# A change to a kernel

A Trainium2 kernel in raw Bass. Each change is traced through the code before it is run; then its result is given, and at the end why.

## The inputs

From the reference program:

~~~python
kernel_name = 'mk_vit_tower_d1_tok_img1024_r4_a5115e'
~~~

The reference program's inputs, by name, type and shape:

~~~text
x: float32 [64, 3, 96, 96]
L0_tok_W: float32 [256, 768]
L0_tok_b: float32 [256]
L0_attn_wq: float32 [256, 256]
L0_attn_bq: float32 [256]
L0_attn_wk: float32 [256, 256]
L0_attn_bk: float32 [256]
L0_attn_wv: float32 [256, 256]
L0_attn_bv: float32 [256]
L0_attn_wo: float32 [256, 256]
L0_attn_bo: float32 [256]
L0_attn_gamma: float32 [256]
L0_attn_beta: float32 [256]
L0_ffn_gate_w: float32 [256, 8]
L0_ffn_w1: float32 [8, 256, 1024]
L0_ffn_w2: float32 [8, 1024, 256]
~~~

## The kernel

This version passes the check below. Parts that the changes do not touch are left out, as marked.

~~~python
from contextlib import ExitStack
import numpy as np
import concourse.bass as bass
from concourse import mybir
F32 = mybir.dt.float32
F32R = mybir.dt.float32r
ALU = mybir.AluOpType
ACT = mybir.ActivationFunctionType
AX = mybir.AxisListType.X
P = 128
B, C, IMG, PATCH = 64, 3, 96, 16
G = IMG // PATCH
N = G * G
# ... lines 14 to 17 left out
E, CAP = 8, 2 * N // 8
HID = 1024
KH = HID // P
UB = 6
UT = UB * N
NU = -(-B // UB)
LASTB = B - (NU - 1) * UB
TT = 3 * N
T = NU * UT
SLOTS = B * CAP
PSLOTS = NU * UB * CAP
# ... lines 29 to 54 left out
def over_units(eng, body, units=NU):
# ... lines 56 to 63 left out
def last_unit(i):
    return isinstance(i, int) and i == NU - 1
def build(nc, x, tok_w, tok_b, wq, bq, wk, bk, wv, bv, wo, bo, gamma, beta, gate_w, w1, w2, masks, out):
# ... lines 67 to 72 left out
    spt_d = dram("spt_scratch", [NU * 2, TT, 2 * TT])
# ... lines 74 to 78 left out
    with top:
# ... lines 80 to 91 left out
        gate_s = sb(top, "gate_s", [P, KD, E])
        nh = sb(top, "nh", [TT, 2])
        hb = sb(top, "hb", [TT, 2 * NU, D])
        x1b = sb(top, "x1b", [TT, 2 * NU, D])
# ... lines 96 to 100 left out
        def two(ap):
# ... lines 102 to 116 left out
        with ExitStack() as ctx, nc.allow_non_contiguous_dma(reason="bias columns"):
# ... lines 118 to 122 left out
            pT = sb(ctx, "pT", [P, KF, UT])
            hTs = sb(ctx, "hTs", [P, KD, UT])
            x1s = sb(ctx, "x1s", [TT, 2, D])
            x1Ts = sb(ctx, "x1Ts", [P, KD, UT])
            qs = sb(ctx, "qs", [P, KD, UT])
            ks = sb(ctx, "ks", [P, KD, UT])
# ... lines 129 to 134 left out
            with nc.Block() as block:
                @block.sync
                def _(sp):
                    def load_x(i, par):
                        nb = LASTB if isinstance(i, int) and i == NU - 1 else UB
# ... lines 140 to 152 left out
                    def store(j):
# ... lines 154 to 156 left out
                        sp.dma_start(v_d[bass.ds(j * UT, UT), :].rearrange("(u t) e -> t u e", u=2), vs[:]).then_inc(s_vst, 16)
                        sp.dma_start(qT_d.rearrange("(h p) t -> p h t", p=P)[:, :, bass.ds(j * UT, UT)], qs[:]).then_inc(s_qkst, 16)
                        sp.dma_start(kT_d.rearrange("(h p) t -> p h t", p=P)[:, :, bass.ds(j * UT, UT)], ks[:]).then_inc(s_qkst, 16)
                    def body(i, par, uses):
                        sp.wait_ge(s_xr, (i + 1) * C)
                        if not (isinstance(i, int) and i >= NU - 2):
                            load_x(i + 2, par)
                        if not (isinstance(i, int) and i == 0):
                            store(i - 1)
                    over_units(sp, body)
                    store(NU - 1)
                    sp.wait_ge(s_qkst, 32 * NU)
                    sp.wait_ge(s_vst, 16 * NU)
                @block.gpsimd
                def _(pool):
# ... lines 172 to 174 left out
                    def body(i, par, uses):
# ... lines 176 to 178 left out
                        nc.gpsimd.tensor_tensor(x1b[:, bass.ds(i * 2, 2), :], x1s[:], two(bo_bc), ALU.add).then_inc(s_x1b, 1)
                    over_units(pool, body)
                @block.tensor
                def _(pe):
# ... lines 183 to 189 left out
                    def patches(i, par, uses):
# ... lines 191 to 193 left out
                        for k in range(KF):
                            for g in range(G):
                                o = (k % 2) * UT + g * UB * G
# ... lines 197 to 200 left out
                    def turn_normed(j):
                        pe.wait_ge(s_x1, j + 1)
                        pe.wait_ge(s_vc, j)
                        for h in range(KD):
                            for u in range(2):
                                last = nc.tensor.transpose(x1T_ps[:, h * UT + u * TT:h * UT + (u + 1) * TT],
                                                           x1s[:, u, h * P:(h + 1) * P], ident[0:TT, 0:TT])
                        last.then_inc(s_x1T, 1)
                    def project(j):
                        pe.wait_ge(s_x1Tc, j + 1)
                        for u in range(2):
                            for k in range(KD):
                                last = nc.tensor.matmul(v_ps[0:TT, u * D:(u + 1) * D], x1Ts[:, k, u * TT:(u + 1) * TT],
                                                        wv_s[:, k, :], start=(k == 0), stop=(k == KD - 1))
                        last.then_inc(s_v, 1)
                        pe.wait_ge(s_qkc, j * 4)
                        for w, ps in ((wq_s, q_ps), (wk_s, k_ps)):
                            for h in range(KD):
                                for k in range(KD):
                                    last = nc.tensor.matmul(ps[:, h * UT:(h + 1) * UT], w[:, k, h * P:(h + 1) * P],
                                                            x1Ts[:, k, :], start=(k == 0), stop=(k == KD - 1))
                            last.then_inc(s_qk, 1)
                    def body(i, par, uses):
                        lag = not (isinstance(i, int) and i == 0)
                        pe.wait_ge(s_pTc, (i + 1) * 3)
                        for h in range(KD):
                            for k in range(KF):
                                last = nc.tensor.matmul(hT_ps[:, h * UT:(h + 1) * UT], wT[:, k, h * P:(h + 1) * P],
# ... lines 229 to 232 left out
                        if not last_unit(i):
                            patches(i + 1, 1 - par, uses + par)
# ... lines 235 to 242 left out
                        if lag:
                            project(i - 1)
# ... lines 245 to 247 left out
                    turn_normed(NU - 1)
                    project(NU - 1)
                @block.scalar
                def _(act):
# ... lines 252 to 255 left out
                    def patches(i):
                        for k in range(3):
                            act.wait_ge(s_pT, i * KF + 2 * k + 2)
                            src = bank[k][:, 0:2 * UT].rearrange("p (k g r) -> p k g r", k=2, g=G)
# ... lines 260 to 263 left out
                    def copy_normed(j):
                        act.wait_ge(s_x1T, j + 1)
                        nc.scalar.activation(x1Ts[:], x1T_ps[:, 0:2 * UT].rearrange("p (k t) -> p k t", k=2),
                                             ACT.Copy).then_inc(s_x1Tc, 1)
                    def queries_keys(j):
                        act.wait_ge(s_qkst, j * 32)
                        for n, (dst, ps, scale) in enumerate(((qs, q_ps, HD ** -0.5), (ks, k_ps, 1.0))):
                            act.wait_ge(s_qk, j * 2 + n + 1)
                            for h in range(KD):
                                nc.scalar.activation(dst[:, h, :], ps[:, h * UT:(h + 1) * UT], ACT.Identity,
                                                     bias=colb[:, n + 1, h:h + 1], scale=scale).then_inc(s_qkc, 1)
                    def body(i, par, uses):
                        lag = not (isinstance(i, int) and i == 0)
                        act.wait_ge(s_hT, i + 1)
                        for h in range(KD):
                            nc.scalar.activation(hTs[:, h, :], hT_ps[:, h * UT:(h + 1) * UT], ACT.Identity,
# ... lines 280 to 290 left out
                    copy_normed(NU - 1)
                    queries_keys(NU - 1)
                @block.vector
                def _(dve):
                    def regroup(i, par, uses):
                        dve.wait_ge(s_x[par], uses * 16 * C)
# ... lines 297 to 303 left out
                    def copy_values(j):
                        dve.wait_ge(s_v, j + 1)
                        dve.wait_ge(s_vst, j * 16)
                        nc.vector.tensor_tensor(vs[:], v_ps[0:TT, :].rearrange("p (u e) -> p u e", u=2), two(bv_bc),
                                                ALU.add).then_inc(s_vc, 1)
                    def body(i, par, uses):
                        if not last_unit(i):
                            regroup(i + 1, 1 - par, uses + par)
# ... lines 312 to 314 left out
                        nc.vector.tensor_tensor(hb[:, bass.ds(i * 2, 2), :], h_ps[0:TT, :].rearrange("p (u e) -> p u e", u=2),
                                                two(be_bc), ALU.add).then_inc(s_hb, 1)
# ... lines 317 to 322 left out
                        if not (isinstance(i, int) and i == 0):
# ... lines 324 to 331 left out
                    copy_values(NU - 1)
# ... lines 333 to 339 left out
        with ExitStack() as ctx:
# ... lines 341 to 354 left out
            def item(i, par, m):
                if m < AI:
                    return i, par, m
                return None if isinstance(i, int) and i == AU - 1 else (i + 1, 1 - par, m - AI)
            with nc.Block() as block:
                @block.sync
                def _(sp):
# ... lines 362 to 370 left out
                    def body(i, par, uses):
                        if not (isinstance(i, int) and i >= AU - 2):
# ... lines 373 to 384 left out
                def _(pool):
# ... lines 386 to 406 left out
                    def body(i, par, uses):
                        if not (isinstance(i, int) and i == AU - 1):
# ... lines 409 to 411 left out
                        if not (isinstance(i, int) and i >= AU - 2):
# ... lines 413 to 417 left out
                def _(dve):
                    def order(i, par, uses):
                        dve.wait_ge(s_q_in[par], uses * 2 * AB * 16)
# ... lines 421 to 423 left out
                        if not (isinstance(i, int) and i < 2):
# ... lines 425 to 427 left out
                    def subtract_max(i, par, m):
# ... lines 429 to 433 left out
                        if not (isinstance(n, int) and n < 2):
# ... lines 435 to 437 left out
                    def context(i, par, m, uses):
# ... lines 439 to 443 left out
                        if m == 0:
                            dve.wait_ge(s_cst[par], (uses - 1) * CST + 16 * (1 - par))
                        nc.vector.tensor_tensor(cs[par][:, m], pv[:, :, 0:HD], rc[b][:].unsqueeze(2).to_broadcast([P, AB, HD]),
                                                ALU.mult).then_inc(s_ctx, 1)
                    def body(i, par, uses):
                        for m in range(AI):
# ... lines 450 to 452 left out
                            context(i, par, m, uses)
                            if m == 0 and not (isinstance(i, int) and i == AU - 1):
                                order(i + 1, 1 - par, uses + par)
# ... lines 456 to 468 left out
                def _(act):
# ... lines 470 to 472 left out
                    def copy_turned(i, par, m):
                        n = i * AI + m
                        act.wait_ge(s_T, n + 1)
                        if not (isinstance(n, int) and n < 2):
                            act.wait_ge(s_PV, n - 1)
                        nc.scalar.activation(pT[m % 2][:], PT[m % 2][0:TT, 0:3 * P], ACT.Copy).then_inc(s_Tc, 1)
                    def body(i, par, uses):
# ... lines 480 to 490 left out
                def _(pe):
                    def scores(i, par, m):
# ... lines 493 to 497 left out
                        if not (isinstance(n, int) and n < 2):
# ... lines 499 to 502 left out
                                                    Kbd[par][:, g].rearrange("p s k -> p (s k)"), start=True, stop=True)
                        last.then_inc(s_S, 1)
                    def turn(i, par, m):
                        n, b = i * AI + m, m % 2
                        pe.wait_ge(s_exp, n + 1)
                        if not (isinstance(n, int) and n < 2):
                            pe.wait_ge(s_Tc, n - 1)
                        for c in range(3):
                            last = nc.tensor.transpose(PT[b][0:width[c], c * P:(c + 1) * P],
                                                       pr[b][:, c * TT:c * TT + width[c]], ident)
                        last.then_inc(s_T, 1)
                    def values(i, par, m):
                        n, b = i * AI + m, m % 2
                        pe.wait_ge(s_Tc, n + 1)
                        if not (isinstance(n, int) and n < 2):
                            pe.wait_ge(s_ctx, n - 1)
                        for h in range(2):
                            for c in range(3):
                                w, k = width[c], width[c] // N * (HD + 1)
                                last = nc.tensor.matmul(PV[b][64 * h:64 * h + N, 51 * c:51 * c + k],
                                                        pT[b][0:w, c * P + 64 * h:c * P + 64 * h + N],
                                                        vb[par][0:w, c, 2 * m + h].rearrange("p s d -> p (s d)")[:, 0:k],
                                                        start=True, stop=True)
                        last.then_inc(s_PV, 1)
                    def body(i, par, uses):
                        for m in range(AI):
                            nxt, nxt2 = item(i, par, m + 1), item(i, par, m + 2)
                            if nxt2:
                                scores(*nxt2)
                            if nxt:
                                turn(*nxt)
                            if m == 0:
                                pe.wait_ge(s_v_in[par], uses * AB * 16)
                            values(i, par, m)
                    pe.wait_ge(s_zb, 6)
                    scores(0, 0, 0)
                    scores(0, 0, 1)
                    turn(0, 0, 0)
                    over_units(pe, body, AU)
        s_c_in = [sem("ctx_in0"), sem("ctx_in1")]
        names = ("c_turned c_copied o_done r_done r_bn r_ag r_ve r_rs n1_done h2_done h2_bn h2_ag h2_ve h2_rs h2_nm x2_done "
                 "x2T_done x2T_copied g_done g_max g_sub g_exp g_sum g_rec p_done X_done Bp_done gt_done eq_done "
                 "eqL_done cnt_done rank_done S_done SP_done xin_done xin_copied SPT_done SPT_copied SPT_stored").split()
        S = {n: sem(n) for n in names}
        s_w1, s_w2 = sem("w1_in"), sem("w2_in")
        s_zy, s_low = sem("xin_zeroed"), sem("low_bf16")
        BF16 = mybir.dt.bfloat16
        xinT = sb(top, "xinT", [P, KD, E, PSLOTS])
        w1s = sb(top, "w1s", [P, KD, HID])
        w2s = sb(top, "w2s", [P, KH, D])
        with ExitStack() as ctx:
            cN = [sb(ctx, f"cN{k}", [TT, 2, D]) for k in range(2)]
            cT = [sb(ctx, f"cT{k}", [P, KD, UT]) for k in range(2)]
            r = sb(ctx, "r", [TT, 2, D])
            n1 = sb(ctx, "n1", [TT, 2, D])
            x2 = [sb(ctx, f"x2_{k}", [TT, 2, D]) for k in range(2)]
            x2T = sb(ctx, "x2T", [P, KD, UT])
            stA, stB = sb(ctx, "stA", [TT, 2, 6]), sb(ctx, "stB", [TT, 2, 6])
            mvA, mvB = sb(ctx, "mvA", [TT, 2, 2]), sb(ctx, "mvB", [TT, 2, 2])
            rsA, rsB = sb(ctx, "rsA", [TT, 2]), sb(ctx, "rsB", [TT, 2])
            veA, veB = sb(ctx, "veA", [TT, 2]), sb(ctx, "veB", [TT, 2])
            nm = sb(ctx, "nm", [TT, 2])
            gm = sb(ctx, "gm", [TT, 2])
            gs = sb(ctx, "gs", [TT, 2])
            gr = sb(ctx, "gr", [TT, 2])
            ge = sb(ctx, "ge", [TT, 2, E])
            pr = [sb(ctx, f"pr{k}", [TT, 2, E]) for k in range(2)]
            X = sb(ctx, "X", [TT, 2, E, N])
            gt, eq = (ctx.enter_context(nc.sbuf_tensor(n, [TT, 2, E, N], BF16)) for n in ("gt", "eq"))
            lowb = ctx.enter_context(nc.sbuf_tensor("lowb", [TT, E, N], BF16))
            rank = sb(ctx, "rank", [TT, 2, E])
            Sm = sb(ctx, "Sm", [TT, 2, E, TS])
# ... lines 575 to 581 stand in the diff
                over_units(eng, body)
                body(NU, NU % 2, NU // 2 + 1)
                body(NU + 1, (NU + 1) % 2, (NU + 1) // 2 + 1)
            with nc.Block() as block:
                def halves(ap):
                    return ap.rearrange("p (u e) -> p u e", u=2)
                @block.sync
                def _(sp):
                    def load(i, par):
                        src = c_d[bass.ds(i * UT, UT), :].rearrange("(u t) e -> t u e", u=2)
                        sp.dma_start(cN[par][:], src).then_inc(s_c_in[par], 16)
                    load(0, 0)
                    load(1, 1)
                    sp.dma_start(w1s[:], w1[0].rearrange("(k p) n -> p k n", p=P)).then_inc(s_w1, 16)
                    sp.dma_start(w2s[:], w2[0].rearrange("(k p) n -> p k n", p=P)).then_inc(s_w2, 16)
                    def store(i):
                        sp.wait_ge(S["SPT_copied"], i + 1)
                        sp.dma_start(spt_d[bass.ds(i * 2, 2)].rearrange("u p n -> p u n"), SPTs[:]).then_inc(S["SPT_stored"], 16)
                    def body(i, par, uses):
                        if not (isinstance(i, int) and i >= NU - 2):
                            sp.wait_ge(S["c_turned"], i + 1)
                            load(i + 2, par)
                        if stages(i)[2]:
                            store(i - 2)
                    over_stages(sp, body)
                    sp.wait_ge(S["SPT_stored"], NU * 16)
                @block.gpsimd
                def _(pool):
                    i36 = mk[0:TT, M_I36:M_I36 + N].unsqueeze(1).to_broadcast([TT, E, N])
                    def norms(i):
# ... lines 612 to 617 stand in the diff
                        pool.wait_ge(S["Bp_done"], j * 2)
                        for u in range(2):
                            nc.gpsimd.tensor_tensor(X[:, u], pr[par][:, u, :].unsqueeze(2).to_broadcast([TT, E, N]), i36,
                                                    ALU.mult).then_inc(S["X_done"], 1)
                    def weighted_slots(j, par):
                        pool.wait_ge(S["SPT_done"], j)
                        for u in range(2):
                            pool.wait_ge(S["S_done"], j * 2 + u + 1)
                            nc.gpsimd.tensor_tensor(SP[:, u], Sm[:, u], pr[par][:, u, :].unsqueeze(2).to_broadcast([TT, E, TS]),
                                                    ALU.mult).then_inc(S["SP_done"], 1)
                    def body(i, par, uses):
# ... lines 629 to 638 stand in the diff
                    def stats(i, src, st, mv, ve, name):
                        for u in range(2):
                            nc.vector.bn_stats(st[:, u, :], src[:, u, :]).then_inc(S[name + "_bn"], 1)
                        dve.wait_ge(S[name + "_bn"], (i + 1) * 2)
                        part_waits(dve)
                        for u in range(2):
                            nc.vector.bn_aggr(mv[:, u, :], st[:, u, :]).then_inc(S[name + "_ag"], 1)
                        dve.wait_ge(S[name + "_ag"], (i + 1) * 2)
                        nc.vector.tensor_scalar(ve[:], mv[:, :, 1], LN_EPS, None, ALU.add).then_inc(S[name + "_ve"], 1)
                    def residual(i):
                        dve.wait_ge(S["o_done"], i + 1)
                        nc.vector.tensor_tensor(r[:], halves(o_ps[0:TT, :]), x1b[:, bass.ds(i * 2, 2), :], ALU.add).then_inc(S["r_done"], 1)
                        dve.wait_ge(S["r_done"], i + 1)
                        stats(i, r, stA, mvA, veA, "r")
                        for u in range(2):
                            nc.vector.scalar_tensor_tensor(out=n1[:, u, :], in0=r[:, u, :], scalar=mvA[:, u, 0:1], in1=ga_bc,
                                                           op0=ALU.subtract, op1=ALU.mult).then_inc(S["n1_done"], 1)
                    def stream(i):
                        dve.wait_ge(S["r_rs"], i + 1)
                        dve.wait_ge(S["n1_done"], (i + 1) * 2)
                        for u in range(2):
                            hu = hb[:, bass.ds(i * 2 + u, 1), :].squeeze(1)
                            nc.vector.scalar_tensor_tensor(out=hu, in0=n1[:, u, :], scalar=rsA[:, u:u + 1], in1=hu,
                                                           op0=ALU.mult, op1=ALU.add).then_inc(S["h2_done"], 1)
                        dve.wait_ge(S["h2_done"], (i + 1) * 2)
                        part_waits(dve)
# ... lines 665 to 670 stand in the diff
                    def gate_max(j):
                        dve.wait_ge(S["g_done"], j + 1)
                        nc.vector.tensor_reduce(gm[:], gps, AX, ALU.max).then_inc(S["g_max"], 1)
                        dve.wait_ge(S["g_max"], j + 1)
                        nc.vector.tensor_tensor(ge[:], gps, gm[:].unsqueeze(2).to_broadcast([TT, 2, E]),
                                                ALU.subtract).then_inc(S["g_sub"], 1)
                    def gate_probs(j, par):
                        dve.wait_ge(S["g_exp"], j + 1)
                        nc.vector.tensor_reduce(gs[:], ge[:], AX, ALU.add).then_inc(S["g_sum"], 1)
                        dve.wait_ge(S["g_sum"], j + 1)
                        nc.vector.reciprocal(gr[:], gs[:]).then_inc(S["g_rec"], 1)
                        dve.wait_ge(S["g_rec"], j + 1)
                        if not (isinstance(j, int) and j < 2):
                            dve.wait_ge(S["SP_done"], (j - 1) * 2)
                        nc.vector.tensor_tensor(pr[par][:], ge[:], gr[:].unsqueeze(2).to_broadcast([TT, 2, E]),
                                                ALU.mult).then_inc(S["p_done"], 1)
                    def compare(j, par):
                        for u in range(2):
                            dve.wait_ge(S["Bp_done"], j * 2 + u + 1)
                            bp = B_ps[u][0:TT, 0:E * N].rearrange("p (e t) -> p e t", e=E)
                            own = pr[par][:, u, :].unsqueeze(2).to_broadcast([TT, E, N])
                            nc.vector.tensor_tensor(eq[:, u], bp, own, ALU.is_equal).then_inc(S["eq_done"], 1)
                            nc.vector.tensor_tensor(gt[:, u], bp, own, ALU.is_gt).then_inc(S["gt_done"], 1)
                    def count(j):
                        for u in range(2):
                            dve.wait_ge(S["eq_done"], j * 2 + u + 1)
                            nc.vector.tensor_tensor(eq[:, u], eq[:, u], lowb[:], ALU.mult).then_inc(S["eqL_done"], 1)
                        for u in range(2):
                            dve.wait_ge(S["gt_done"], j * 2 + u + 1)
                            dve.wait_ge(S["eqL_done"], j * 2 + u + 1)
                            nc.vector.tensor_tensor(gt[:, u], gt[:, u], eq[:, u], ALU.add).then_inc(S["cnt_done"], 1)
                    def slots(j):
                        for u in range(2):
                            dve.wait_ge(S["cnt_done"], j * 2 + u + 1)
                            nc.vector.tensor_reduce(rank[:, u, :], gt[:, u], AX, ALU.add).then_inc(S["rank_done"], 1)
                        iota = mk[0:TT, M_IOTA:M_IOTA + TS].unsqueeze(1).to_broadcast([TT, E, TS])
                        dve.wait_ge(S["xin_done"], j * 2)
                        dve.wait_ge(S["SP_done"], j * 2)
                        for u in range(2):
                            dve.wait_ge(S["rank_done"], j * 2 + u + 1)
                            nc.vector.tensor_tensor(Sm[:, u], rank[:, u, :].unsqueeze(2).to_broadcast([TT, E, TS]), iota,
                                                    ALU.is_equal).then_inc(S["S_done"], 1)
                    def body(i, par, uses):
# ... lines 714 to 733 stand in the diff
                    over_stages(dve, body)
                @block.scalar
                def _(act):
                    def gate_exp(j):
                        act.wait_ge(S["g_sub"], j + 1)
                        nc.scalar.activation(ge[:], ge[:], ACT.Exp).then_inc(S["g_exp"], 1)
                    def norm(i, par):
                        act.wait_ge(S["h2_nm"], i + 1)
                        if not (isinstance(i, int) and i < 2):
                            act.wait_ge(S["xin_done"], (i - 1) * 2)
                        for u in range(2):
                            last = nc.scalar.activation(x2[par][:, u, :], hb[:, bass.ds(i * 2 + u, 1), :].squeeze(1), ACT.Identity,
                                                        bias=nm[:, u:u + 1], scale=rsB[:, u:u + 1])
                        last.then_inc(S["x2_done"], 1)
                    def gathered(j):
                        for u in range(2):
                            act.wait_ge(S["xin_done"], j * 2 + u + 1)
                            for h in range(KD):
                                last = nc.scalar.activation(xinT[:, h, :, bass.ds((j * 2 + u) * TS, TS)],
                                                            xin_ps[u][:, h * E * TS:(h + 1) * E * TS].rearrange("p (e s) -> p e s", e=E),
                                                            ACT.Copy)
                            last.then_inc(S["xin_copied"], 1)
                        act.wait_ge(S["SPT_done"], j + 1)
                        act.wait_ge(S["SPT_stored"], j * 16)
                        nc.scalar.activation(SPTs[:], spt_ps[0:TT, 0:4 * TT].rearrange("p (u n) -> p u n", u=2),
                                             ACT.Copy).then_inc(S["SPT_copied"], 1)
                    def copy_context(i, par):
                        act.wait_ge(S["c_turned"], i + 1)
                        if not (isinstance(i, int) and i < 2):
                            act.wait_ge(S["o_done"], i - 1)
                        nc.scalar.activation(cT[par][:], cT_ps[:, 0:2 * UT].rearrange("p (k t) -> p k t", k=2),
                                             ACT.Copy).then_inc(S["c_copied"], 1)
                    def body(i, par, uses):
                        here, one, two = stages(i)
                        if not (isinstance(i, int) and i >= NU - 2):
# ... lines 769 to 778 stand in the diff
                    copy_context(0, 0)
                    copy_context(1, 1)
                    act.wait_ge(s_zy, 1)
                    over_stages(act, body)
                @block.tensor
                def _(pe):
# ... lines 785 to 790 stand in the diff
                                                           cN[par][:, u, h * P:(h + 1) * P], ident[0:TT, 0:TT])
                        last.then_inc(S["c_turned"], 1)
                    def project(i, par, uses):
                        pe.wait_ge(S["c_copied"], i + 1)
                        pe.wait_ge(S["r_done"], i)
                        for u in range(2):
                            for k in range(KD):
                                last = nc.tensor.matmul(o_ps[0:TT, u * D:(u + 1) * D], cT[par][:, k, u * TT:(u + 1) * TT],
                                                        wo_s[:, k, :], start=(k == 0), stop=(k == KD - 1))
                        last.then_inc(S["o_done"], 1)
# ... lines 801 to 808 stand in the diff
                                                        gate_s[:, k, :], start=(k == 0), stop=(k == KD - 1))
# ... lines 810 to 816 stand in the diff
                                             X[:, u].rearrange("p e t -> p (e t)"), start=True, stop=True).then_inc(S["Bp_done"], 1)
                    def gather(j, par):
                        pe.wait_ge(S["xin_copied"], j * 2)
                        for u in range(2):
                            pe.wait_ge(S["S_done"], j * 2 + u + 1)
                            for h in range(KD):
# ... lines 823 to 828 stand in the diff
                            for q in range(2):
                                last = nc.tensor.transpose(spt_ps[0:TT, (2 * u + q) * TT:(2 * u + q + 1) * TT],
                                                           SP[:, u, 4 * q:4 * q + 4, :].rearrange("p e s -> p (e s)"),
                                                           ident[0:TT, 0:TT])
# ... lines 833 to 848 stand in the diff
                            for h in range(KD):
                                for u in range(2):
                                    last = nc.tensor.transpose(x2T_ps[:, h * UT + u * TT:h * UT + (u + 1) * TT],
                                                               x2[par][:, u, h * P:(h + 1) * P], ident[0:TT, 0:TT])
                            last.then_inc(S["x2T_done"], 1)
                    turn_context(0, 0, 1)
                    turn_context(1, 1, 1)
                    project(0, 0, 1)
                    over_stages(pe, body)
        s_l1, s_gelu, s_y, s_yc = sem("l1_done"), sem("gelu_done"), sem("y_done"), sem("y_copied")
        s_w1h, s_w1l, s_w2h, s_w2l = sem("w1_hi"), sem("w1_lo"), sem("w2_hi"), sem("w2_lo")
        s_xh, s_xl, s_hh, s_hl = sem("xin_hi"), sem("xin_lo"), sem("hidden_hi"), sem("hidden_lo")
        HS = SLOTS // 2
        QW = KD * HID // 4
        PARTS = ((0, 0), (0, 1), (1, 0))
        with ExitStack() as ctx:
            def sbr(name, shape):
                return ctx.enter_context(nc.sbuf_tensor(name, shape, F32R))
            w1p = [sbr("w1_hi_s", [P, KD, HID]), sbr("w1_lo_s", [P, KD, HID])]
            w2p = [sbr("w2_hi_s", [P, KH, D]), sbr("w2_lo_s", [P, KH, D])]
            xp = [sbr("xin_hi_s", [P, KD, SLOTS]), sbr("xin_lo_s", [P, KD, SLOTS])]
            hp = [sbr("hidden_hi_s", [P, KH, SLOTS]), sbr("hidden_lo_s", [P, KH, SLOTS])]
            hf = [sb(ctx, f"hidden{k}", [P, HS]) for k in range(4)]
            def quarter(t, q):
                return t[:].rearrange("p k n -> p (k n)")[:, q * QW:(q + 1) * QW]
            with nc.Block() as block:
                def experts(eng, body):
                    body(0)
                    with eng.Fori(1, E - 1) as e:
                        body(e)
                    body(E - 1)
                def final(e):
                    return isinstance(e, int) and e == E - 1
                @block.sync
                def _(sp):
                    with sp.Fori(1, E) as e:
                        sp.wait_ge(s_w1l, e * 4)
                        sp.dma_start(w1s[:], w1[bass.ds(e, 1)].rearrange("o (k p) n -> p (o k) n", p=P)).then_inc(s_w1, 16)
                        sp.wait_ge(s_w2l, e * KH)
                        sp.dma_start(w2s[:], w2[bass.ds(e, 1)].rearrange("o (k p) n -> p (o k) n", p=P)).then_inc(s_w2, 16)
                @block.tensor
                def _(pe):
                    def body(e):
                        for m in range(KH):
                            if m == 0:
                                pe.wait_ge(s_w1l, (e + 1) * 4)
                                pe.wait_ge(s_xl, e + 1)
                            for n in range(2):
                                j = (2 * m + n) % 4
                                if not (isinstance(e, int) and e == 0 and 2 * m + n < 4):
                                    pe.wait_ge(s_gelu, e * 16 + 2 * m + n - 3)
                                for k in range(KD):
                                    for a, b in PARTS:
                                        last = nc.tensor.matmul(bank[j][:, 0:HS], w1p[a][:, k, m * P:(m + 1) * P],
                                                                xp[b][:, k, n * HS:(n + 1) * HS],
                                                                start=(k == 0 and (a, b) == PARTS[0]),
                                                                stop=(k == KD - 1 and (a, b) == PARTS[-1]))
                                last.then_inc(s_l1, 1)
                        pe.wait_ge(s_w2l, (e + 1) * KH)
                        for f in range(KD):
                            for n in range(2):
                                pe.wait_ge(s_yc, e * 4)
                                for m in range(KH):
                                    if f == 0:
                                        pe.wait_ge(s_hl, e * 16 + 2 * m + n + 1)
                                    for a, b in PARTS:
                                        last = nc.tensor.matmul(bank[4 + 2 * f + n][:, 0:HS], w2p[a][:, m, f * P:(f + 1) * P],
                                                                hp[b][:, m, n * HS:(n + 1) * HS],
                                                                start=(m == 0 and (a, b) == PARTS[0]),
                                                                stop=(m == KH - 1 and (a, b) == PARTS[-1]))
                                last.then_inc(s_y, 1)
                    experts(pe, body)
                @block.scalar
                def _(act):
# ... lines 923 to 927 left out
                    def body(e):
                        act.wait_ge(s_w2, (e + 1) * 16)
                        act.wait_ge(s_y, e * 4)
                        for m in range(KH):
                            nc.scalar.activation(w2p[0][:, m], w2s[:, m], ACT.Copy).then_inc(s_w2h, 1)
                            for n in range(2):
                                i = 2 * m + n
                                act.wait_ge(s_l1, e * 16 + i + 1)
                                if not (isinstance(e, int) and e == 0 and i < 4):
# ... lines 937 to 958 left out
                def _(dve):
                    def split_tokens(e):
                        src = xinT[:, :, e, 0:SLOTS] if isinstance(e, int) else xinT[:, :, bass.ds(e, 1), 0:SLOTS]
                        def part(k):
                            return xp[k][:] if isinstance(e, int) else xp[k][:].unsqueeze(2)
# ... lines 964 to 991 left out
        with ExitStack() as ctx:
            spt = [sb(ctx, f"spt{k}", [TT, 2, 2 * TT]) for k in range(2)]
            ys = [sb(ctx, f"ys{k}", [P, 2, KD, E, TS]) for k in range(2)]
# ... lines 995 to 997 left out
            with nc.Block() as block:
                @block.sync
                def _(sp):
# ... lines 1001 to 1005 left out
                    def body(i, par, uses):
                        sp.wait_ge(s_comb, i + 1)
                        if not (isinstance(i, int) and i >= NU - 2):
                            load(i + 2, par)
                        sp.wait_ge(s_out, i + 1)
                        if isinstance(i, int) and i == NU - 1:
                            t0 = i * UT
# ... lines 1013 to 1015 left out
                        else:
                            sp.dma_start(rows[bass.ds(i * UT, UT), :].rearrange("(u t) e -> t u e", u=2), os_[par][:]).then_inc(s_ost[par], 16)
                    over_units(sp, body)
                    sp.wait_ge(s_ost[0], (NU + 1) // 2 * 16 + 16)
                    sp.wait_ge(s_ost[1], NU // 2 * 16)
                @block.gpsimd
                def _(pool):
                    def body(i, par, uses):
                        if not (isinstance(i, int) and i < 2):
# ... lines 1025 to 1031 left out
                def _(pe):
                    def turn(i, par):
                        pe.wait_ge(s_ys, i + 1)
                        if not (isinstance(i, int) and i < 2):
# ... lines 1036 to 1042 left out
                    def body(i, par, uses):
                        if not (isinstance(i, int) and i == NU - 1):
                            turn(i + 1, 1 - par)
                        pe.wait_ge(s_ysl, (i + 1) * 2)
                        pe.wait_ge(s_spt[par], uses * 16)
                        if not (isinstance(i, int) and i < 2):
# ... lines 1049 to 1057 left out
                def _(act):
                    def body(i, par, uses):
                        act.wait_ge(s_yt, i + 1)
                        if not (isinstance(i, int) and i < 2):
# ... lines 1062 to 1067 left out
                def _(dve):
                    def body(i, par, uses):
                        dve.wait_ge(s_comb, i + 1)
                        dve.wait_ge(s_ost[par], (uses - 1) * 16)
# ... lines 1072 to 1091 left out
~~~

## The check

Each version is built for the chip and then run in the instruction-level simulator with its race detector on. The run must end, and the outputs must be finite and agree with the reference within bounds. A version can fail by a data race, a semaphore race, a deadlock, NaN or inf, wrong values, a read of memory that it has not written, or a refusal by the build. The simulator fills memory that was never written with NaN and refuses most reads of bytes that still belong to an earlier tile.

## Change 1, to the kernel above

~~~diff
--- before.py
+++ after.py
@@ -575,7 +575,7 @@
             SP = sb(ctx, "SP", [TT, 2, E, TS])
             SPTs = sb(ctx, "SPTs", [TT, 2, 2 * TT])
             o_ps, x2T_ps, cT_ps, B_ps, xin_ps, spt_ps = bank[0], bank[1], bank[2], bank[3:5], bank[5:7], bank[7]
-            g_ps = B_ps[0][0:TT, E * N:E * N + 2 * E]
+            g_ps = cT_ps[0:TT, 2 * UT:2 * UT + 2 * E]
             def stages(i):
                 return [not isinstance(i, int) or 0 <= i - k < NU for k in range(3)]
             def over_stages(eng, body):
@@ -612,6 +612,7 @@
                         pool.wait_ge(S["r_ve"], i + 1)
                         nc.gpsimd.tensor_tensor(rsA[:], veA[:], nh[:], ALU.pow).then_inc(S["r_rs"], 1)
                         pool.wait_ge(S["h2_ve"], i + 1)
+                        pool.wait_ge(S["x2_done"], i)
                         nc.gpsimd.tensor_tensor(rsB[:], veB[:], nh[:], ALU.pow).then_inc(S["h2_rs"], 1)
                     def spreadable(j, par):
                         pool.wait_ge(S["p_done"], j + 1)
@@ -629,10 +630,10 @@
                         here, one, two = stages(i)
                         if here:
                             norms(i)
+                        if two:
+                            weighted_slots(i - 2, par)
                         if one:
                             spreadable(i - 1, 1 - par)
-                        if two:
-                            weighted_slots(i - 2, par)
                     over_stages(pool, body)
                 @block.vector
                 def _(dve):
@@ -665,6 +666,7 @@
                         stats(i, hb[:, bass.ds(i * 2, 2), :], stB, mvB, veB, "h2")
                     def shift(i):
                         dve.wait_ge(S["h2_rs"], i + 1)
+                        dve.wait_ge(S["x2_done"], i)
                         nc.vector.scalar_tensor_tensor(out=nm[:], in0=mvB[:, :, 0], scalar=-1.0, in1=rsB[:],
                                                        op0=ALU.mult, op1=ALU.mult).then_inc(S["h2_nm"], 1)
                     gps = g_ps.rearrange("p (u e) -> p u e", u=2)
@@ -714,20 +716,19 @@
                         here, one, two = stages(i)
                         if here:
                             residual(i)
+                            stream(i)
                         if two:
                             compare(i - 2, par)
-                        if one:
-                            gate_max(i - 1)
-                        if here:
-                            stream(i)
-                        if one:
-                            gate_probs(i - 1, 1 - par)
-                        if two:
-                            count(i - 2)
                         if here:
                             shift(i)
                         if two:
+                            count(i - 2)
+                        if one:
+                            gate_max(i - 1)
+                        if two:
                             slots(i - 2)
+                        if one:
+                            gate_probs(i - 1, 1 - par)
                     nc.vector.memset(xinT[:, :, :, SLOTS:PSLOTS], 0.0).then_inc(s_zy, 1)
                     nc.vector.tensor_copy(lowb[:], mk[0:TT, M_LOW:M_LOW + N].unsqueeze(1).to_broadcast([TT, E, N])).then_inc(s_low, 1)
                     dve.wait_ge(s_low, 1)
@@ -769,10 +770,11 @@
                             copy_context(i + 2, par)
                         if one:
                             gate_exp(i - 1)
+                        if here:
+                            norm(i, par)
                         if two:
                             gathered(i - 2)
                         if here:
-                            norm(i, par)
                             act.wait_ge(S["x2T_done"], i + 1)
                             nc.scalar.activation(x2T[:], x2T_ps[:, 0:2 * UT].rearrange("p (k t) -> p k t", k=2),
                                                  ACT.Copy).then_inc(S["x2T_copied"], 1)
@@ -785,6 +787,8 @@
                     def turn_context(i, par, uses):
                         pe.wait_ge(s_c_in[par], uses * 16)
                         pe.wait_ge(S["c_copied"], i)
+                        if not (isinstance(i, int) and i < 4):
+                            pe.wait_ge(S["g_sub"], i - 3)
                         for h in range(KD):
                             for u in range(2):
                                 last = nc.tensor.transpose(cT_ps[:, h * UT + u * TT:h * UT + (u + 1) * TT],
@@ -801,8 +805,7 @@
                     def gate(j):
                         pe.wait_ge(S["x2T_copied"], j + 1)
                         pe.wait_ge(S["g_sub"], j)
-                        if not (isinstance(j, int) and j == 0):
-                            pe.wait_ge(S["gt_done"], j * 2)
+                        pe.wait_ge(S["c_copied"], min(j + 4, NU) if isinstance(j, int) else j + 4)
                         for u in range(2):
                             for k in range(KD):
                                 last = nc.tensor.matmul(g_ps[:, u * E:(u + 1) * E], x2T[:, k, u * TT:(u + 1) * TT],
@@ -810,7 +813,6 @@
                         last.then_inc(S["g_done"], 1)
                     def spread(j):
                         pe.wait_ge(S["gt_done"], j * 2)
-                        pe.wait_ge(S["g_sub"], j + 1)
                         for u in range(2):
                             pe.wait_ge(S["X_done"], j * 2 + u + 1)
                             nc.tensor.matmul(B_ps[u][0:TT, 0:E * N], mk[0:TT, M_BLK:M_BLK + TT],
@@ -823,6 +825,7 @@
                                 last = nc.tensor.matmul(xin_ps[u][:, h * E * TS:(h + 1) * E * TS], x2[par][:, u, h * P:(h + 1) * P],
                                                         Sm[:, u].rearrange("p e s -> p (e s)"), start=True, stop=True)
                             last.then_inc(S["xin_done"], 1)
+                    def turn_slots(j):
                         pe.wait_ge(S["SP_done"], j * 2 + 2)
                         pe.wait_ge(S["SPT_copied"], j)
                         for u in range(2):
@@ -833,16 +836,17 @@
                         last.then_inc(S["SPT_done"], 1)
                     def body(i, par, uses):
                         here, one, two = stages(i)
-                        if two:
-                            spread(i - 2)
+                        if not (isinstance(i, int) and i >= NU - 1):
+                            project(i + 1, 1 - par, uses + par)
                         if not (isinstance(i, int) and i >= NU - 2):
                             turn_context(i + 2, par, uses + 1)
-                        if not (isinstance(i, int) and i >= NU - 1):
-                            project(i + 1, 1 - par, uses + par)
                         if one:
                             gate(i - 1)
                         if two:
                             gather(i - 2, par)
+                            turn_slots(i - 2)
+                        if one:
+                            spread(i - 1)
                         if here:
                             pe.wait_ge(S["x2_done"], i + 1)
                             pe.wait_ge(S["x2T_copied"], i)
~~~

### Trace

1. The hunks, in order.
 - `g_ps` moves from `B_ps[0]` (bank 3) to `cT_ps` (bank 2), columns 432 to 447.
 - Pool `norms` gains `wait_ge(S["x2_done"], i)` before `rsB`.
 - Pool runs `weighted_slots(i - 2)` before `spreadable(i - 1)`.
 - `shift` gains the same x2_done wait before `nm`.
 - The vector body becomes residual, stream, compare, shift, count, gate_max, slots, gate_probs.
 - ACT runs `norm` before `gathered`.
 - `turn_context` gains a g_sub wait.
 - `gate` swaps its gt_done wait for c_copied.
 - `spread` loses its g_sub wait.
 - `gather` is split, with `turn_slots` as the second part.
 - The PE body becomes project, turn_context, gate, gather, turn_slots, spread(i - 1), turn of x2.

2. Constants: N=36, TT=108, UT=216, NU=11, E=8. The new `g_ps` ends at column 432+16=448, below 512, so it fits one 2 KiB bank. Its columns are disjoint from `cT_ps[:, 0:432]`, but a bank conflict goes by bank and quadrant, as the Trainium skill says under "PSUM bank collisions". Every ACT, DVE and PE access to bank 2 must therefore be ordered.

3. Can PE `gate` meet ACT `copy_context` in bank 2? In body i, PE issues `turn_context(i + 2)` and then `gate(i - 1)`, which waits c_copied >= j+4 = i+3, so copies 0 to i+2 are done. Trip i=1: j=0, value 4, and turn 3 was issued just before. Trip i=5: value 8, turn 7 issued. Trip i=8: value 11. Trips 9, 10 and 11 give `min(...,11)` = 11. Total copies are 2 in the prologue plus 9 in bodies 0 to 8, which is 11. Symbolic trips also issue `turn_context(i + 2)`, so their i is at most 8 if the copies stay within range. No copy is in flight and every threshold is reachable.

4. Can the next `turn_context` overwrite bank 2 under the DVE gate reads? `turn_context(i + 2)` in body i waits g_sub >= (i+2)-3 = i-1, while the last gate issued was gate(i-2), whose subtract is increment number i-1. Trip i=2: argument 4, g_sub >= 1, gate(0) read. Arguments 0 to 3 come before any gate. Trip i=8: argument 10, g_sub >= 7, gate(6) read. `g_max` is earlier on the same queue and is itself waited before the subtract. ACT `copy_context(i + 2)` needs c_turned, so it too is behind that g_sub. This conflict closes.

5. Accumulation bits: u=0 opens with start and closes before u=1 starts in the same bank. The start clears bits, not data, and u=0 is complete by then. The context values have already been copied, and the next transposes only overwrite. Nothing is lost.

6. Bank 3 and 4: `spread(i - 1)` waits gt_done >= (i-1)*2, meaning compare(0..i-2) has read both halves. The eq read precedes the gt read on the DVE queue, which is strict FIFO by the skill's ScalarE/VectorE queue statement. No gate data is left there, so dropping the g_sub wait exposes nothing. X: `spreadable(i - 1)` waits Bp_done >= (i-1)*2, so the prior matmuls have read it.

7. rsB, nm, veB, mvB with `stream(i)` earlier. Pool writes rsB(i) after x2_done >= i, so norm(i-1) has read rsB and nm; x2_done also implies h2_nm, so shift(i-1) has read rsB. DVE writes nm(i) after x2_done >= i. veB(i) is written after shift(i-1) waited h2_rs >= i. mvB(i) is written by `bn_aggr` with no direct wait on h2_nm i. Does that leave a write after read open? Reader and writer are both on DVE; `residual(i)` increments r_done after shift(i-1), and DVE waits for it before `stats`. The passing printed code credits such later increments: gt_done alone protects the eq read of `B_ps`. Ordered.

8. rsA and n1: stream(i-1) waits h2_done >= 2i before body i, so both are free when residual(i) and norms(i) rewrite them. veA was read before r_rs i, already waited.

9. pr, ge, gm, gs, gr, rank. `gate_probs(i - 1)` writes pr[1-par], last used by token unit i-3. It waits SP_done >= (i-2)*2, so weighted_slots(i-3) is through. compare(i-3) was earlier on DVE, and DVE waited for its eq_done and gt_done in count(i-3); X(i-3) was consumed by its Bp. ge, gm, gs, gr: compare(i-2) waited Bp_done of i-2, which follows X_done and p_done of i-2, so all earlier reads ended. rank(i-2) is rewritten after that same Bp_done, and PE issued gather(i-3), waiting S_done, before spread(i-2). The Sm rewrite waits xin_done and SP_done at (i-2)*2.

10. x2 and x2T: `norm(i)` waits xin_done >= (i-1)*2, so gather(i-2) has read x2[par]. It no longer follows `gathered(i - 2)`, but that reads only `xin_ps` and `spt_ps`. gather(i-2) waits xin_copied >= (i-2)*2, and turn_slots waits SPT_copied >= i-2. gate(i-1) reads x2T before PE issues transposes(i), whose completion ACT awaits before rewriting.

11. Can the new order lock up? Trip 0: DVE residual(0), stream(0) with pool rsA; rsB waits x2_done 0; shift, norm(0), PE turn, x2T copy. Trip 1: PE project(2) waits r_done 2, turn_context(3), gate(0); DVE stream(1), shift(1) needs x2_done 1, which holds; gate_max(0); ACT exp; gate_probs(0); pool X(0); spread(0); norm(1) has no xin wait, and PE ends with turn(1).

12. Trip i=2 and middle trips. compare(i-2) uses the spread issued in PE body i-1. shift(i) needs x2_done i from ACT body i-1. gate_max(i-1) needs gate(i-1), which needs x2T_copied i and c_copied i+3. slots(i-2) follows, then gather(i-2), then ACT norm(i). Pool weighted_slots(i-2) needs S_done only, and turn_slots follows it. gate_probs(i-1) needs g_exp, which ACT issued ahead of norm. Then X(i-1) and spread(i-1). PE's wait for x2_done i+1 needs gather(i-2), already done. Had pool kept spreadable first, turn_slots would still be fed later; the present order also has no backward edge.

13. Tail: body 11 has one (j=10) and two (j=9). gate(10) needs x2T_copied 11 and g_sub 10, then gather(9), turn_slots(9), spread(10). Body 12 has two only: compare(10) needs Bp_done 22, which spread(10) brought; then count, slots, gather, turn_slots, gathered. SP stores 11 times and awaits 176.

14. Legality: added instructions are waits only, and `min` runs only on Python ints. GpSimd still touches SBUF only. The inner lines of `over_units` are left out, but the reordered stages keep its calls.

15. The riskiest new access is the gate matmul in bank 2, between ACT copies and DVE reads. `pe.wait_ge(S["c_copied"], ...)` closes one side and the g_sub wait in `turn_context` the other. The mvB rewrite is second, closed by queue order with the r_done wait. No fault stands, so the forecast is a run that ends with correct values.

Verdict before the run: it passes the check (chance of passing: 88 in 100).

### Result

The version passed the check.

## Why change 1 passed

A near version failed with a data race:

~~~text
RaceCondition: Single-core race (core 0)
WRITE(rsB) without proper synchronization with prior op READ(rsB) which is Activation instruction #278, but this WRITE is only synchronized with Activation instructions through #276.
Prior Instruction I-4572 : ACT Activation wait:S[h2_nm]>=1 out=[dt.float32@x2_0_set:[[512, 108], [1, 256]]] in=[dt.float32@hb_set:[[5632, 108], [1, 256]], dt.float32@nm_set:[[2, 108], [1, 1]], dt.float32@rsB_set:[[2, 108], [1, 1]], 0] func=ActivationFunctionType.Identity 
[cut]
~~~

From that version to this one:

~~~diff
--- before.py
+++ after.py
@@ -613,4 +613,5 @@
                         nc.gpsimd.tensor_tensor(rsA[:], veA[:], nh[:], ALU.pow).then_inc(S["r_rs"], 1)
                         pool.wait_ge(S["h2_ve"], i + 1)
+                        pool.wait_ge(S["x2_done"], i)
                         nc.gpsimd.tensor_tensor(rsB[:], veB[:], nh[:], ALU.pow).then_inc(S["h2_rs"], 1)
                     def spreadable(j, par):
@@ -666,4 +667,5 @@
                     def shift(i):
                         dve.wait_ge(S["h2_rs"], i + 1)
+                        dve.wait_ge(S["x2_done"], i)
                         nc.vector.scalar_tensor_tensor(out=nm[:], in0=mvB[:, :, 0], scalar=-1.0, in1=rsB[:],
                                                        op0=ALU.mult, op1=ALU.mult).then_inc(S["h2_nm"], 1)
~~~

The easiest place to break was `rsB`. `norm(i - 1)` on ACT reads it as `scale=rsB[:, u:u + 1]`, and Pool's next `pow` overwrites it.

Before the change, the vector body ran `gate_max(i - 1)` ahead of `stream(i)`. That gate needs `g_done`, hence `x2T_copied`, `x2T_done` and `x2_done` of unit i-1. So `h2_ve` for unit i already came after the ACT reads.

Now `stream(i)` comes first, right after `residual(i)`, and that chain no longer stands in front of `h2_ve`. `pool.wait_ge(S["x2_done"], i)` restores the order directly: the increment sits on the last ACT instruction of `norm`.

The near version lacks it. Its message names `WRITE(rsB)` against the ACT read #278, synchronized only through #276. The read waits `S[h2_nm]>=1` and writes `x2_0`, so it is `norm(0)`; the writer is likely the `pow` of `norms(1)`.

`nm` had the same exposure. The added wait in `shift` covers it, though with the Pool wait in place `h2_rs >= i + 1` already implies `x2_done >= i`. Either wait alone was not run. The rule, that a rewrite must be ordered after another engine's last read, comes from the message.

On a chip. No chip run of this version is shown, and a pass in the simulator leaves that open.

The trace in hindsight. The decisive step is step 7, which closes `rsB` and `nm` with `x2_done >= i`. It does not say which chain guarded them before `stream` moved, and step 15 ranks bank 2 and `mvB` as the riskiest, while the near version broke at `rsB`. The recount holds: 11 context copies, `g_ps` ending at column 448, `Bp_done` 22, 176 for the stores. One sentence of step 12 is false: `weighted_slots(i - 2)` does not need `S_done` only, since it also waits `SPT_done >= i - 2`. That wait is met by `turn_slots(i - 3)` in PE body i-1, so the conclusion on deadlock stands. Step 14 rests partly on the left-out inner lines of `over_units`. The pass settles, for the simulator only, the doubt on `mvB` in step 7 and the bank 2 orderings in steps 3 and 4.

To carry over. When a producer stage is moved ahead of a stage whose wait indirectly covered another engine's reads, list each single buffer that the moved stage's consumers rewrite, and find the wait that now follows its last read.
